# A change to a kernel

A Trainium2 kernel in raw Bass. Each change is traced through the code before it is run; then its result is given, and at the end why.

## The inputs

From the reference program:

~~~python
kernel_name = 'mk_lm_tower_d2_tok_ids2048_r4_48239a'
~~~

The reference program's inputs, by name, type and shape:

~~~text
x: int32 [8, 256]
L0_tok_Wq: float32 [4, 512, 128]
L0_tok_Wk: float32 [4, 512, 128]
L0_attn_Wr: float32 [2048, 512]
L0_attn_Wk: float32 [2048, 512]
L0_attn_Wv: float32 [2048, 512]
L0_attn_Wo: float32 [512, 2048]
L0_attn_time_decay: float32 [16, 128]
L0_attn_time_first: float32 [16, 128]
L0_attn_time_mix_k: float32 [1, 1, 512]
L0_attn_time_mix_v: float32 [1, 1, 512]
L0_attn_time_mix_r: float32 [1, 1, 512]
L0_ffn_w1: float32 [2048, 512]
L0_ffn_b1: float32 [2048]
L0_ffn_w2: float32 [512, 2048]
L0_ffn_b2: float32 [512]
L1_attn_Wq: float32 [512, 2048]
L1_attn_Wk: float32 [512, 2048]
L1_attn_Wv: float32 [512, 2048]
L1_attn_Wo: float32 [2048, 512]
L1_ffn_lut: float32 [16]
L1_ffn_gate_idx: int32 [1376, 512]
L1_ffn_up_idx: int32 [1376, 512]
L1_ffn_down_idx: int32 [512, 1376]
~~~

## The kernel

This version passes the check below. Parts that the changes do not touch are left out, as marked.

~~~python
from contextlib import ExitStack
import concourse.bass as bass
from concourse import mybir
ALU = mybir.AluOpType
ACT = mybir.ActivationFunctionType
AX = mybir.AxisListType
F32 = mybir.dt.float32
F16 = mybir.dt.float16
BF16 = mybir.dt.bfloat16
I32 = mybir.dt.int32
I16 = mybir.dt.int16
P = 128
B, S, D = 8, 256, 512
KT = D // P
NTOK = B * S
NT = NTOK // P
CH = 512
NC = NTOK // CH
TPC = CH // P
LAYERS = 4
HEADS = 16
FF = 2048
GLU = 1376
PW = 2048
# ... lines 25 to 27 left out
R_GROUPS = HEADS // RG
F_GROUPS = FF // (4 * P)
# ... lines 30 to 35 left out
WORK = 7430
DEC = 256
# ... lines 38 to 41 left out
RW_PIECES = 2 * R_GROUPS
RW_UNITS = NC * R_GROUPS
RW_SLOT = [(0, 3, 1, 2)[q % 4] for q in range(RW_UNITS - R_GROUPS)] + [(0, 3, 2)[q % 3] for q in range(R_GROUPS)]
P_RW = LAYERS // 2
# ... lines 46 to 50 left out
K_ID, K_MASK, K_IOTA, K_ROW, K_PET, K_PE = 0, 128, 256, 260, 772, 1796
N_CONST = K_PE + 2 * D
PASSES = ((0, 0), (0, 1), (1, 0))
def build(nc, a):
    with ExitStack() as ctx:
        def sb(name, shape, dt):
            return ctx.enter_context(nc.sbuf_tensor(name, shape, dt))
        def sem(name):
            return ctx.enter_context(nc.semaphore(name))
        h = sb("h", [P, NT, D], F32)
        planes = sb("planes", [P, 6, KT * NTOK], F16)
# ... lines 62 to 69 stand in the diff
        lutx = sb("lutx", [P, 8], I32)
        stat = sb("stat", [P, TPC, 6], F32)
        mv = sb("mv", [P, NT, 2], F32)
        rstd = sb("rstd", [P, NT], F32)
        half = sb("half", [P, TPC], F32)
        wsum = sb("wsum", [P, 8], F32)
# ... lines 76 to 79 left out
        work = sb("work", [P, WORK], F32)
        ps = ctx.enter_context(nc.psum_tensor("ps", [P, 8, 512], F32))
        dec_dram = a["glu_dec"]
        rw16 = nc.dram_tensor("rw16", (P, RW_PIECES, 2 * PW), F16, kind="Internal").ap()
        def w32(at, n):
            return work[:, at:at + n]
        def w16(at, n):
            return work[:, at:at + n // 2].bitcast(F16)
        def act_T(plane):
            return planes[:, plane, :].rearrange("p (k t) -> p k t", k=KT)
        tokT = [act_T(0), act_T(1)]
# ... lines 91 to 97 stand in the diff
        pT = [w16(1792 + i * 384, 768) for i in range(2)]
        b2row = planes[:, 4, :].bitcast(F32).rearrange("p (k t) -> p k t", k=KT)[:, 0:2, (NC - 1) * CH // 2:NC * CH // 2]
        tok_tmp = [w32(2560 + i * 512, 512) for i in range(4)]
        stg_full = [sem(f"stg_full{i}") for i in range(2)]
        consts_in, rest_in, b2_in = (sem(x) for x in (
            "consts_in", "rest_in", "b2_in"))
        w_ready = sem("w_ready")
        setup_done, abs_done, wsum_ps, scale_done, b2_added = (sem(x) for x in (
# ... lines 106 to 121 stand in the diff
            "mix_tmp", "mix_y", "mix_hi", "mix_lo"))
        r_ps, k2_ps, v_ps = (sem(x) for x in (
            "r_ps", "k2_ps", "v_ps"))
        r_sb, k_sb, kv_sb, scan_done, s_sb, o32_sb, o_hi, o_lo = (sem(x) for x in (
            "r_sb", "k_sb", "kv_sb", "scan_done", "s_sb", "o32_sb", "o_hi", "o_lo"))
        rw_hi, rw_lo, rw_out, rw_acc = (sem(x) for x in (
            "rw_hi", "rw_lo", "rw_out", "rw_acc"))
        rw_stored = [sem(f"rw_stored{i}") for i in range(2)]
# ... lines 130 to 146 left out
        te, ve, se, ge = nc.tensor, nc.vector, nc.scalar, nc.gpsimd
# ... lines 148 to 158 left out
        def pe_project(u, bank, done, w, x, between=None):
            for kt in range(KT):
                if kt == 1 and between is not None:
                    between()
                for n, (i, j) in enumerate(PASSES):
                    mm = te.matmul(ps[:, bank, :], w(i, kt), x(j, kt), start=(kt == 0 and n == 0),
                                   stop=(kt == KT - 1 and n == 2))
            mm.then_inc(done, 1)
        def pe_scores(pe, u):
            pe.wait_ge(q_split, u + 1)
            pe.wait_ge(k_split, u + 1)
            for b in range(2):
                t0 = b * S
# ... lines 172 to 182 stand in the diff
            for b in range(2):
                for i in range(3):
                    at = b * 384 + i * P
                    mm = te.transpose(ps[:, 4 + b, i * P:i * P + P], prob[:, at:at + P], ident[:, :])
            mm.then_inc(pT_ps, 1)
        def act_q(act, u):
            act.wait_ge(q_ps, u + 1)
            se.activation(qs[0], ps[:, 0, :], ACT.Copy, scale=SCALE).then_inc(q_hi, 1)
        def act_k(act, u):
            act.wait_ge(k_ps, u + 1)
            se.activation(ks[0], ps[:, 1, :], ACT.Copy).then_inc(k_hi, 1)
        def dve_q(dve, u):
            dve.wait_ge(q_hi, u + 1)
            ve.scalar_tensor_tensor(qs[1], ps[:, 0, :], SCALE, qs[0], ALU.mult, ALU.subtract).then_inc(q_split, 1)
        def dve_k(dve, u):
            dve.wait_ge(k_hi, u + 1)
# ... lines 199 to 204 stand in the diff
            act.wait_ge(row_max, u + 1)
            for b in range(2):
                se.activation(prob[:, b * 384:b * 384 + P], ps[:, 2, b * P:b * P + P], ACT.Exp,
                              bias=nmax[:, b:b + 1], accum_out=rsum[:, b:b + 1])
                last = se.activation(prob[:, b * 384 + P:b * 384 + 384], ps[:, 3, b * S:b * S + S], ACT.Exp,
                                     bias=nmax[:, 2 + b:3 + b], accum_out=rsum[:, 2 + b:3 + b])
            last.then_inc(exps, 1)
        def dve_norm(dve, u):
            dve.wait_ge(exps, u + 1)
            ve.reciprocal(rinv[:, :], rsum[:, :]).then_inc(inv_sum, 1)
            dve.wait_ge(inv_sum, u + 1)
            for b in range(2):
                x = prob[:, b * 384:b * 384 + P]
                ve.tensor_scalar(x, x, rinv[:, b:b + 1], None, ALU.mult)
                x = prob[:, b * 384 + P:b * 384 + 384]
                last = ve.tensor_scalar(x, x, rinv[:, 2 + b:3 + b], None, ALU.mult)
            last.then_inc(probs, 1)
        pT_view = ps[:, 4:6, 0:384]
        def act_pT(act, u):
            act.wait_ge(pT_ps, u + 1)
            se.activation(pT[0].rearrange("p (b k) -> p b k", b=2), pT_view, ACT.Copy).then_inc(pT_hi, 1)
        def dve_pT(dve, u):
# ... lines 227 to 281 stand in the diff
        def ln_bank(e):
            if 4 <= e < 48:
                return ps[:, 3 if e < 44 else 6, :]
            return ps[:, (6 if e < 4 else 4) + e % 2, :]
        def middle(plane, kt):
            at = kt * NTOK + CH
            return planes[:, plane, at:at + 2 * CH].bitcast(F32)
        def ln_dve_chunk(dve, f, c, chain):
            for j in range(TPC):
                ins = ve.bn_stats(stat[:, j, :], h[:, c * TPC + j, :])
# ... lines 292 to 330 left out
        def ln_chunk(eng, part, f, c):
            for j in range(TPC):
                part(eng, f, c, j)
        def last_pair(eng, p, pairs):
            return eng.If(p > pairs - 2)
        def first_pair(eng, p):
            return eng.If(p < 1)
# ... lines 338 to 348 left out
        def x_buf(c):
            at = w32(3584, 4 * 514) if c == 0 else stg_flat[:, 0:4 * 514]
            return at.rearrange("p (k b t) -> p k b t", k=KT, b=2)
# ... lines 352 to 606 left out
        def split(pool, k, before, dst, nth, n=PW):
# ... lines 608 to 617 left out
        FF_LAG, FF_BUF = 4, 6
# ... lines 619 to 747 left out
        MU = LAYERS * NC
        vT = [[planes[:, 4, (q * 2 + i) * 2048:(q * 2 + i) * 2048 + 2048].rearrange("p (t d) -> p t d", t=TPC) for i in range(2)] for q in range(2)]
        oH = [[[planes[:, 5, ((q * 4 + j) * 2 + i) * 512:((q * 4 + j) * 2 + i) * 512 + 512] for i in range(2)] for j in range(4)] for q in range(2)]
        VB, OB, FB = 7, 6, 7
        def mo_u(p, s, j):
            return p * 32 + MU + 4 * s + j
        def mo_q(pe, p, s, j, which, between=None):
# ... lines 755 to 782 left out
        TAIL_BANK = [FB, 0, 1, 2]
# ... lines 784 to 857 left out
        def mo_dve_acc(dve, p, s, tt, bank=FB):
# ... lines 859 to 956 left out
        def mix_dve(dve, c, kt):
            def lo(x):
                dve.wait_ge(mix_hi, x + 1)
                ve.tensor_tensor(mix_dst(x, 1), mix_out(x), mix_dst(x, 0), ALU.subtract).then_inc(mix_lo, 1)
# ... lines 961 to 967 left out
            for w in range(3):
# ... lines 969 to 971 left out
                col = (C_MR, C_MK, C_MV)[w] + kt
                ve.scalar_tensor_tensor(mix_out(e).rearrange("p (b t) -> p b t", b=2), mix_t(c, q % 2),
                                        par[:, col:col + 1], x[:, kt, :, 0:256], ALU.mult, ALU.add).then_inc(mix_y, 1)
                if w > 0:
                    lo(e - 1)
            lo(e)
        def mix_act(act, c, kt):
# ... lines 979 to 1082 stand in the diff
                    if s < 7:
                        nxt(eng, p, s + 1)
                    else:
# ... lines 1086 to 1111 stand in the diff
            sp.dma_start(tok_cols[:, CH:NTOK], a["tok_cols"][:, CH:NTOK]).then_inc(rest_in, 16)
            for i in range(1, LAYERS):
                if i >= 2:
                    sp.wait_ge(w_ready, i - 1)
                sp.dma_start(stg[:, i % 2, 0:1024], a["tok_w"][i]).then_inc(stg_full[i % 2], 16)
            def load_rw32(j):
                sp.dma_start(stg[:, 0, :], a["rw_w"][j]).then_inc(stg_full[0], 16)
            def load_ff(i):
                sp.dma_start(stg[:, i % 2, :], a["ff_w"][i]).then_inc(stg_full[i % 2], 16)
            def load_abs(i):
                sp.dma_start(stg[:, 1, :], a["ff_w"][i]).then_inc(stg_full[1], 16)
            sp.wait_ge(w_ready, LAYERS - 1)
# ... lines 1124 to 1148 stand in the diff
                g = q % R_GROUPS
                if RW_SLOT[q] < 2:
                    at = 8192 if RW_SLOT[q] == 0 else 0
                    dst = wa[:, at:at + 8192].rearrange("p (a n) -> p a n", a=2)
                    src = rw16[:, 2 * g:2 * g + 2, :]
                else:
                    x = 2 * RW_SLOT[q] - 2
                    dst = planes[:, x:x + 2, :].rearrange("p a (k t) -> p (a k) t", k=KT)[:, :, CH:3 * CH]
# ... lines 1157 to 1162 stand in the diff
                sp.wait_ge(dec_chain, i * DEC_OPS + 3 + 1)
                if i < DEC_BLOCKS - 1:
# ... lines 1165 to 1205 left out
            for i in range(6):
# ... lines 1207 to 1211 left out
                sp.wait_ge(w_ready, WR_GL + i - 1)
                sp.dma_start(stg[:, i % 2, 0:n], dec_dram[:, at:at + n]).then_inc(stg_full[i % 2], 16)
# ... lines 1214 to 1217 left out
            sp.wait_ge(out_sem, 16 * NC)
        @block.gpsimd
# ... lines 1220 to 1236 stand in the diff
            def slot_free(slot):
                last = max(q for q in range(RW_UNITS) if RW_SLOT[q] == slot)
                pool.wait_ge(rw_out, RG * (last + 1))
# ... lines 1240 to 1274 left out
            gl_w(1)
            for b in range(GDEC_BLOCKS):
# ... lines 1277 to 1292 stand in the diff
            rw_act_all(act)
            ff_act_all(act)
            act.wait_ge(g_lo, NF)
            act_q(act, MU)
            act_k(act, MU)
# ... lines 1298 to 1309 left out
        def _(dve):
            k = [0]
            def chain(ins):
# ... lines 1313 to 1319 stand in the diff
            ve.memset(wsc[:, :], 0.0).then_inc(rw_stored[1], 16)
            ve.memset(rsum[:, :], 0.0).then_inc(dec_out, 16)
            ve.memset(stat[:, :, :], 0.0).then_inc(dec_chain, 1)
# ... lines 1323 to 1371 stand in the diff
            for b in range(2):
                for x in (kv_buf, s_buf):
                    ins = ve.memset(x[:, b, 0:1], 0.0)
# ... lines 1375 to 1422 left out
                    gdec_step(t, 4 + j)
            for j in range(TPC):
# ... lines 1425 to 1436 stand in the diff
            ff_pe(pe)
            pe.wait_ge(ff_acc, TPC * NC)
            mo_v(pe, 0, 0, 0)
            pe_scores(pe, MU)
# ... lines 1441 to 1488 left out
    parts, at = [], 0
# ... lines 1490 to 1505 left out
    consts = np.concatenate([
        np.eye(P, dtype=f), np.where(i[None, :] > i[:, None], f(-1e30), f(0)),
        (i[:, None] + P * np.arange(KT)[None, :]).astype(f),
        np.broadcast_to(np.arange(D, dtype=f), (P, D)), flat(rows(enc.T, S)), flat(rows(enc, D))], axis=1)
# ... lines 1510 to 1522 left out
~~~

## The check

Each version is built for the chip and then run in the instruction-level simulator with its race detector on. The run must end, and the outputs must be finite and agree with the reference within bounds. A version can fail by a data race, a semaphore race, a deadlock, NaN or inf, wrong values, a read of memory that it has not written, or a refusal by the build. The simulator fills memory that was never written with NaN and refuses most reads of bytes that still belong to an earlier tile.

## Change 1, to the kernel above

~~~diff
--- before.py
+++ after.py
@@ -62,8 +62,7 @@
         wa = sb("wa", [P, 16384], F16)
         stg = sb("stg", [P, 2, PW], F32)
         ident = sb("ident", [P, P], F32)
-        identb = sb("identb", [P, P], BF16)
-        maskb = sb("maskb", [P, P], BF16)
+        causal = sb("causal", [P, P], F32)
         par = sb("par", [P, N_PAR], F32)
         wdec = sb("wdec", [P, HEADS], F32)
         wtmp = sb("wtmp", [P, HEADS], F32)
@@ -91,7 +90,7 @@
         def encR(half_, tt):
             at = (tt % TPC) * NTOK + (tt // TPC) * CH
             return planes[:, 2 + half_, at:at + D]
-        setup32 = planes[:, 4:6, :].rearrange("p a b -> p (a b)").bitcast(F32)
+        h_flat = h.rearrange("p t d -> p (t d)")
         qs = [w16(i * 256, CH) for i in range(2)]
         ks = [w16(512 + i * 256, CH) for i in range(2)]
         prob = w32(1024, 768)
@@ -106,16 +105,20 @@
             "setup_done", "abs_done", "wsum_ps", "scale_done", "b2_added"))
         dve_chain, act_chain, pool_chain, dec_chain = (sem(x) for x in (
             "dve_chain", "act_chain", "pool_chain", "dec_chain"))
-        enc32, enc_hi, enc_lo, enc_lo_rows = (sem(x) for x in (
-            "enc32", "enc_hi", "enc_lo", "enc_lo_rows"))
+        enc32, enc_hi, enc_lo, row32, row_hi, row_lo = (sem(x) for x in (
+            "enc32", "enc_hi", "enc_lo", "row32", "row_hi", "row_lo"))
+        ew_ps, ew_hi, ew_lo, p1_hi, p1_lo = (sem(x) for x in (
+            "ew_ps", "ew_hi", "ew_lo", "p1_hi", "p1_lo"))
+        pt_ps, pt_hi, pt_lo, pr_ps, pr_hi, pr_lo = (sem(x) for x in (
+            "pt_ps", "pt_hi", "pt_lo", "pr_ps", "pr_hi", "pr_lo"))
         q_ps, k_ps, q_hi, k_hi, q_split, k_split = (sem(x) for x in (
             "q_ps", "k_ps", "q_hi", "k_hi", "q_split", "k_split"))
-        scored, row_max, exps, inv_sum, probs = (sem(x) for x in (
-            "scored", "row_max", "exps", "inv_sum", "probs"))
+        scored, masked, row_max, exps, inv_sum, probs = (sem(x) for x in (
+            "scored", "masked", "row_max", "exps", "inv_sum", "probs"))
         pT_ps, pT_hi, pT_split = (sem(x) for x in (
             "pT_ps", "pT_hi", "pT_split"))
-        to_ps, to_hi, to_free = (sem(x) for x in (
-            "to_ps", "to_hi", "to_free"))
+        to_ps, to_free = (sem(x) for x in (
+            "to_ps", "to_free"))
         ln_stat, ln_rstd, ln_x_ready, ln_T, ln_hi, ln_done = (sem(x) for x in (
             "ln_stat", "ln_rstd", "ln_x_ready", "ln_T", "ln_hi", "ln_done"))
         mix_tmp, mix_y, mix_hi, mix_lo = (sem(x) for x in (
@@ -172,11 +175,9 @@
                 first = ps[:, 2, b * P:b * P + P]
                 second = ps[:, 3, b * S:b * S + S]
                 for n, (i, j) in enumerate(PASSES):
-                    te.matmul(first, qs[i][:, t0:t0 + P], ks[j][:, t0:t0 + P], start=(n == 0), stop=False)
-                te.matmul(first, identb[:, :], maskb[:, :], start=False, stop=True)
+                    te.matmul(first, qs[i][:, t0:t0 + P], ks[j][:, t0:t0 + P], start=(n == 0), stop=(n == 2))
                 for n, (i, j) in enumerate(PASSES):
-                    te.matmul(second, qs[i][:, t0 + P:t0 + S], ks[j][:, t0:t0 + S], start=(n == 0), stop=False)
-                mm = te.matmul(second[:, P:S], identb[:, :], maskb[:, :], start=False, stop=True)
+                    mm = te.matmul(second, qs[i][:, t0 + P:t0 + S], ks[j][:, t0:t0 + S], start=(n == 0), stop=(n == 2))
             mm.then_inc(scored, 1)
         def pe_transpose_probs(pe, u):
             pe.wait_ge(probs, u + 1)
@@ -199,6 +200,11 @@
             ve.tensor_tensor(ks[1], ps[:, 1, :], ks[0], ALU.subtract).then_inc(k_split, 1)
         def dve_max(dve, u):
             dve.wait_ge(scored, u + 1)
+            mask = causal.rearrange("p (b k) -> p b k", b=1).to_broadcast([P, 2, P])
+            for x in (ps[:, 2, 0:S].rearrange("p (b k) -> p b k", b=2), ps[:, 3, :].rearrange("p (b k) -> p b k", b=2)[:, :, P:S]):
+                ins = ve.tensor_tensor(x, x, mask, ALU.add)
+            ins.then_inc(masked, 1)
+            dve.wait_ge(masked, u + 1)
             ve.tensor_reduce(nmax[:, 0:2], ps[:, 2, 0:S].rearrange("p (b k) -> p b k", b=2), AX.X, ALU.max, negate=True)
             ve.tensor_reduce(nmax[:, 2:4], ps[:, 3, :].rearrange("p (b k) -> p b k", b=2), AX.X, ALU.max, negate=True).then_inc(row_max, 1)
         def act_exp(act, u):
@@ -227,55 +233,130 @@
             dve.wait_ge(pT_hi, u + 1)
             ve.tensor_tensor(pT[1].rearrange("p (b k) -> p b k", b=2), pT_view,
                              pT[0].rearrange("p (b k) -> p b k", b=2), ALU.subtract).then_inc(pT_split, 1)
-        def tok_project(pe, l, u, c, q, bank, done):
+        TOK = [(0, 0), (0, 1), (1, 0), (0, 2), (1, 1), (2, 0), (0, 3), (1, 2), (2, 1), (3, 0), (1, 3), (2, 2), (3, 1), (2, 3), (3, 2), (3, 3)]
+        def nth(l, c, layers):
+            return sum(x in layers for x, _ in TOK[:TOK.index((l, c)) + 1])
+        OUT_AT = [TOK.index((LAYERS - 1, c)) + 1 for c in range(NC)]
+        def outs_before(u):
+            return TPC * sum(x < u for x in OUT_AT)
+        LN_UNIT = OUT_AT[0] + 2
+        TOK_W = wa[:, 8192:16384].rearrange("p (i l q k d) -> p i l q k d", i=2, l=LAYERS, q=2, k=KT)
+        def chunk_rows(half_, c, which):
+            return act_T(4 + half_)[:, which:which + 3:2, c * CH:c * CH + 384]
+        def p_rows(half_, c, b):
+            return act_T(4 + half_)[:, 2 * b, c * CH:c * CH + 384]
+        def p_cols(half_, c, b):
+            return act_T(4 + half_)[:, 2 * b + 1, c * CH:c * CH + 384]
+        def ew_tile(l, half_, tt):
+            at = l % 2 * 8192 + tt * 512 + half_ * 256
+            return h16[:, at:at + 256]
+        def ew_pair(l, half_, c, b):
+            at = l % 2 * 8192 + (c * TPC + 2 * b) * 512
+            return h16[:, at:at + 1024].rearrange("p (t i d) -> p t i d", t=2, i=2)[:, :, half_, :]
+        h16 = h_flat.bitcast(F16)
+        def tok_project0(pe, u, c, q, bank, done):
             if q == 0:
-                pe.wait_ge(enc_lo, 4 * (c + 1))
-                if c == 0:
-                    pe.wait_ge(w_ready, l + 1)
-            base = 8192
-            def w(i, kt):
-                at = base + i * 4096 + q * 512 + kt * P
-                if isinstance(l, int):
-                    return wa[:, at + l * 1024:at + l * 1024 + P]
-                return wa[:, bass.ds(l * 1024 + at, P)]
-            pe_project(u, bank, done, w, lambda j, kt: tokT[j][:, kt, c * CH:c * CH + CH])
-        TOK_OUT = [("T", i) for i in range(KT)] + [("R", i) for i in (1, 0, 3, 2)]
-        TOK_BANK = [0, 1, 6, 7] * 2
-        def tok_out_mm(pe, u, c, last_layer):
+                pe.wait_ge(enc_lo, KT * (c + 1))
+                pe.wait_ge(w_ready, 1)
+            pe_project(u, bank, done, lambda i, kt: TOK_W[:, i, 0, q, kt, :], lambda j, kt: tokT[j][:, kt, c * CH:c * CH + CH])
+        def tok_project(pe, u):
+            l, c = TOK[u]
+            if u > OUT_AT[0]:
+                pe.wait_ge(to_free, outs_before(u - 1))
+            if l == 0:
+                tok_project0(pe, u, c, 0, 0, q_ps)
+                tok_project0(pe, u, c, 1, 1, k_ps)
+                return
+            if l == 1:
+                pe.wait_ge(pT_split, TOK.index((0, c)) + 1)
+            else:
+                pe.wait_ge(pt_lo, nth(l - 1, c, (1, 2, 3)))
+            pe.wait_ge(ew_lo, 2 * nth(l - 1, c, (0, 1, 2)))
+            for q, done in ((0, q_ps), (1, k_ps)):
+                for b in range(2):
+                    for n, (i, j) in enumerate(PASSES):
+                        te.matmul(ps[:, q, b * S:b * S + S], ew_tile(l, i, c * TPC + 2 * b)[:, q * P:q * P + P],
+                                  p_cols(j, c, b)[:, 0:S], start=(n == 0), stop=False)
+                    for n, (i, j) in enumerate(PASSES):
+                        mm = te.matmul(ps[:, q, b * S + P:b * S + S], ew_tile(l, i, c * TPC + 2 * b + 1)[:, q * P:q * P + P],
+                                       p_cols(j, c, b)[:, S:384], start=False, stop=(n == 2))
+                mm.then_inc(done, 1)
+        def tok_ew(pe, u, b):
+            l, c = TOK[u]
+            k = nth(l, c, (0, 1, 2)) - 1
+            if b == 0:
+                pe.wait_ge(enc_lo, KT * (c + 1))
+                pe.wait_ge(w_ready, l + 2)
+                if outs_before(u + 1) > 0:
+                    pe.wait_ge(to_free, outs_before(u + 1))
+                if u > LN_UNIT:
+                    pe.wait_ge(ln_done, TPC)
+                if u > 0 and nth(*TOK[u - 1], (1, 2)) > 0:
+                    pe.wait_ge(pr_lo, nth(*TOK[u - 1], (1, 2)))
+            if k > 0:
+                pe.wait_ge(ew_lo, 2 * k - 1 + b)
+            for z in range(2):
+                tt = c * TPC + 2 * b + z
+                for kt in range(KT):
+                    for n, (i, j) in enumerate(PASSES):
+                        mm = te.matmul(ps[:, 6 + b, z * S:z * S + S].rearrange("p (q d) -> p q d", q=2),
+                                       tokT[j][:, kt, tt * P:tt * P + P], TOK_W[:, i, l + 1, :, kt, :],
+                                       start=(kt == 0 and n == 0), stop=(kt == KT - 1 and n == 2))
+            mm.then_inc(ew_ps, 1)
+        def tok_pt(pe, u):
+            l, c = TOK[u]
             pe.wait_ge(pT_split, u + 1)
-            pe.wait_ge(enc_lo_rows, 4 * (c + 1))
-            outs = TOK_OUT[4:] if last_layer else TOK_OUT
-            for n, (kind, i) in enumerate(outs):
-                bank = TOK_BANK[n]
-                pe.wait_ge(to_free, (96 + 4 * c + n + 1) if last_layer else u * 8 + n + 1)
-                if kind == "T":
-                    for b in range(2):
-                        k0 = c * TPC + 2 * b
-                        for m, (x, y) in enumerate(PASSES):
-                            te.matmul(ps[:, bank, b * S:b * S + S], encR(x, k0)[:, i * P:i * P + P],
-                                      pT[y][:, b * 384:b * 384 + S], start=(m == 0), stop=False)
-                        for m, (x, y) in enumerate(PASSES):
-                            mm = te.matmul(ps[:, bank, b * S + P:b * S + S], encR(x, k0 + 1)[:, i * P:i * P + P],
-                                           pT[y][:, b * 384 + S:b * 384 + 384], start=False, stop=(m == 2))
-                else:
-                    b, late = i // 2, i % 2
-                    k0 = c * TPC + 2 * b
-                    terms = [(k0, P if late else 0)] + ([(k0 + 1, S)] if late else [])
-                    for z, (kk, at) in enumerate(terms):
-                        for m, (x, y) in enumerate(PASSES):
-                            mm = te.matmul(ps[:, bank, :], pT[y][:, b * 384 + at:b * 384 + at + P], encR(x, kk),
-                                           start=(z == 0 and m == 0), stop=(z == len(terms) - 1 and m == 2))
+            if l == 1:
+                pe.wait_ge(p1_lo, nth(0, c, (0,)))
+            else:
+                pe.wait_ge(pr_lo, nth(l - 1, c, (1, 2)))
+            for b in range(2):
+                at, t0 = ps[:, 4 + b, :], b * 384
+                for n, (x, y) in enumerate(PASSES):
+                    te.matmul(at[:, 0:S], p_rows(x, c, b)[:, 0:P], pT[y][:, t0:t0 + S], start=(n == 0), stop=False)
+                for n, (x, y) in enumerate(PASSES):
+                    te.matmul(at[:, P:S], p_rows(x, c, b)[:, P:S], pT[y][:, t0 + S:t0 + 384], start=False, stop=(n == 2))
+                for n, (x, y) in enumerate(PASSES):
+                    mm = te.matmul(at[:, S:384], p_rows(x, c, b)[:, S:384], pT[y][:, t0 + S:t0 + 384], start=(n == 0), stop=(n == 2))
+            mm.then_inc(pt_ps, 1)
+        def tok_pr(pe, u):
+            l, c = TOK[u]
+            for b in range(2):
+                pe.wait_ge(ew_lo, 2 * nth(l, c, (0, 1, 2)) - 1 + b)
+                at, t0 = ps[:, 6 + b, :], b * 384
+                for n, (x, y) in enumerate(PASSES):
+                    te.matmul(at[:, P:384], pT[y][:, t0 + S:t0 + 384], p_rows(x, c, b)[:, P:384], start=(n == 0), stop=False)
+                for n, (x, y) in enumerate(PASSES):
+                    te.matmul(at[:, P:S], pT[y][:, t0 + P:t0 + S], p_rows(x, c, b)[:, 0:P], start=False, stop=(n == 2))
+                for n, (x, y) in enumerate(PASSES):
+                    mm = te.matmul(at[:, 0:P], pT[y][:, t0:t0 + P], p_rows(x, c, b)[:, 0:P], start=(n == 0), stop=(n == 2))
+            mm.then_inc(pr_ps, 1)
+        TOK_OUT = [1, 3, 0, 2]
+        def tok_out(pe, c):
+            u = OUT_AT[c]
+            if c == 0:
+                pe.wait_ge(row_lo, NT)
+            if c > 1:
+                pe.wait_ge(ln_done, TPC)
+            pe.wait_ge(ew_lo, 2 * nth(*TOK[u - 1], (0, 1, 2)))
+            pe.wait_ge(pr_lo, nth(*TOK[u - 1], (1, 2)))
+            pe.wait_ge(pt_lo, nth(LAYERS - 1, c, (1, 2, 3)))
+            for n, i in enumerate(TOK_OUT):
+                b, late = i // 2, i % 2
+                if TPC * c + n >= 2:
+                    pe.wait_ge(to_free, TPC * c + n - 1)
+                k0 = c * TPC + 2 * b
+                terms = [(k0, P if late else 0)] + ([(k0 + 1, S)] if late else [])
+                for z, (kk, at) in enumerate(terms):
+                    for m, (x, y) in enumerate(PASSES):
+                        mm = te.matmul(ps[:, 6 + n % 2, :], p_cols(y, c, b)[:, at:at + P], encR(x, kk),
+                                       start=(z == 0 and m == 0), stop=(z == len(terms) - 1 and m == 2))
                 mm.then_inc(to_ps, 1)
-        def tok_dst(c, n, half_):
-            kind, i = TOK_OUT[n]
-            if kind == "T":
-                return tokT[half_][:, i, c * CH:c * CH + CH]
-            return encR(half_, c * TPC + i)
         def ln_x(e):
             if 4 <= e < 16:
                 return middle(*((0, 2), (0, 3), (1, 0), (1, 1))[e % 4]).rearrange("p (k t) -> p k t", k=2)
             if e < 32:
-                x = planes[:, 4 + e % 4 // 2, :].bitcast(F32).rearrange("p (k t) -> p k t", k=KT)
+                x = planes[:, (0 if e < 4 else 4) + e % 4 // 2, :].bitcast(F32).rearrange("p (k t) -> p k t", k=KT)
                 at = ((NC - 1) * CH if e < 16 else 0) // 2
                 return x[:, 2 * (e % 2):2 * (e % 2) + 2, at:at + CH // 2]
             return w32(5382 + e % 4 * 512, 512).rearrange("p (k t) -> p k t", k=2)
@@ -979,104 +1060,181 @@
             for e in range(12 * c + 3 * kt, 12 * c + 3 * kt + 3):
                 act.wait_ge(mix_y, e + 1)
                 se.activation(mix_dst(e, 0), mix_out(e), ACT.Copy).then_inc(mix_hi, 1)
-        MIX_AT = [(), (0,), (1,), (2, 3)]
-        def rw_split_act(act, l, c):
-            k, half_ = c % 2, wa[:, c % 2 * 2 * PW:c % 2 * 2 * PW + PW]
-            act.wait_ge(stg_full[0], l * 64 + 16 * (P_RW + c + 1))
-            act.wait_ge(rw_stored[k], l * 32 + 16 * (c // 2 + 1))
-            se.activation(half_, stg[:, 0, :], ACT.Copy).then_inc(rw_hi, 1)
+        def rw_split_act(act, j):
+            act.wait_ge(stg_full[0], 16 * (P_RW + j + 1))
+            act.wait_ge(rw_stored[j % 2], 16 * (j // 2 + 1))
+            se.activation(wa[:, j % 2 * 2 * PW:j % 2 * 2 * PW + PW], stg[:, 0, :], ACT.Copy).then_inc(rw_hi, 1)
         def rw_split_pool(pool, j):
             pool.wait_ge(rw_hi, j + 1)
             at = j % 2 * 2 * PW
             for x in range(0, PW, CH):
                 ins = ge.tensor_tensor(wa[:, at + PW + x:at + PW + x + CH], stg[:, 0, x:x + CH], wa[:, at + x:at + x + CH], ALU.subtract)
             ins.then_inc(rw_lo, 1)
-        def tok_pe(pe, l, c, nxt):
-            u = l * 4 + c
-            if nxt is not None:
-                pe.wait_ge(to_free, 96 + 4 * c + 2 if isinstance(l, int) else u * 8 + 2)
-                tok_project(pe, nxt[0], u + 1, nxt[1], 0, 0, q_ps)
-                tok_project(pe, nxt[0], u + 1, nxt[1], 1, 1, k_ps)
-            pe_transpose_probs(pe, u)
-            if isinstance(l, int) and c == 1:
-                ln_chunk(pe, ln_pe, 0, 0)
-            if nxt is not None:
-                pe_scores(pe, u + 1)
-            if isinstance(l, int) and c == 1:
-                pe.wait_ge(ln_done, 4)
-            tok_out_mm(pe, u, c, isinstance(l, int) and l == LAYERS - 1)
-        def tok_act(act, l, c, nxt):
-            u = l * 4 + c
-            last = isinstance(l, int) and l == LAYERS - 1
-            if nxt is not None:
-                act_q(act, u + 1)
-                act_k(act, u + 1)
-            act_pT(act, u)
-            if last and c == 1:
-                ln_chunk(act, mix_act_copy, 0, 0)
-            def out(n):
-                act.wait_ge(to_ps, u * 8 + n + 1)
-                se.activation(tok_dst(c, n, 0), ps[:, TOK_BANK[n], :], ACT.Copy).then_inc(to_hi, 1)
-            if not last:
-                out(0), out(1)
-            if nxt is not None:
-                act_exp(act, u + 1)
-            if not last:
-                for n in range(2, 8):
-                    out(n)
+        COLS_AT = {0: 2, 3: 3}
+        ROWS_AT = {4: (0, 1, 2), 5: (3, 4, 5), 6: (6, 7, 8), 7: (9, 10, 11), 8: (12, 13), 9: (14, 15)}
+        MIX_AT = {LN_UNIT + kt: kt for kt in range(KT)}
+        assert LN_UNIT + KT == LAYERS * NC
+        def tok_pe(pe):
+            tok_project0(pe, 0, 0, 0, 0, q_ps)
+            tok_project0(pe, 0, 0, 1, 1, k_ps)
+            pe_scores(pe, 0)
+            for u, (l, c) in enumerate(TOK):
+                if u < MU - 1:
+                    tok_project(pe, u + 1)
+                if u in OUT_AT:
+                    tok_out(pe, OUT_AT.index(u))
+                if l < LAYERS - 1:
+                    tok_ew(pe, u, 0)
+                if u > 0:
+                    if TOK[u - 1][0] > 0:
+                        pe.wait_ge(pt_lo, nth(*TOK[u - 1], (1, 2, 3)))
+                    else:
+                        pe.wait_ge(pT_split, u)
+                pe_transpose_probs(pe, u)
+                if u == LN_UNIT:
+                    pe.wait_ge(pr_lo, nth(*TOK[u - 1], (1, 2)))
+                    pe.wait_ge(ew_lo, 2 * nth(*TOK[u - 1], (0, 1, 2)))
+                    ln_chunk(pe, ln_pe, 0, 0)
+                if u < MU - 1:
+                    pe_scores(pe, u + 1)
+                if l < LAYERS - 1:
+                    tok_ew(pe, u, 1)
+                if l > 0:
+                    tok_pt(pe, u)
+                if l in (1, 2):
+                    tok_pr(pe, u)
+            tok_out(pe, NC - 1)
+        def tok_act_out(act, c):
+            for n, i in enumerate(TOK_OUT):
+                act.wait_ge(to_ps, TPC * c + n + 1)
+                se.activation(h[:, c * TPC + i, :], ps[:, 6 + n % 2, :], ACT.Copy).then_inc(to_free, 1)
+        def tok_act_ew(act, u, b):
+            l, c = TOK[u]
+            act.wait_ge(ew_ps, 2 * nth(l, c, (0, 1, 2)) - 1 + b)
+            se.activation(ew_pair(l + 1, 0, c, b), ps[:, 6 + b, :].rearrange("p (t d) -> p t d", t=2), ACT.Copy).then_inc(ew_hi, 1)
+        def cols_act(act, c):
+            for n in range(KT * c, KT * c + KT):
+                act.wait_ge(enc32, n + 1)
+                se.activation(tokT[0][:, n % KT, c * CH:c * CH + CH], tok_tmp[n % 4], ACT.Copy).then_inc(enc_hi, 1)
+        def tok_act(act):
+            cols_act(act, 0), cols_act(act, 1)
+            act_q(act, 0)
+            act_k(act, 0)
+            act_exp(act, 0)
+            for u, (l, c) in enumerate(TOK):
+                if u < MU - 1:
+                    act_q(act, u + 1)
+                    act_k(act, u + 1)
+                if u in OUT_AT:
+                    tok_act_out(act, OUT_AT.index(u))
+                if l < LAYERS - 1:
+                    tok_act_ew(act, u, 0)
+                if l == 0:
+                    act.wait_ge(probs, u + 1)
+                    se.activation(chunk_rows(0, c, 0), prob.rearrange("p (b k) -> p b k", b=2), ACT.Copy).then_inc(p1_hi, 1)
+                    act.wait_ge(pT_ps, u + 1)
+                    se.activation(chunk_rows(0, c, 1), pT_view, ACT.Copy).then_inc(pT_hi, 1)
+                    act.wait_ge(p1_lo, nth(0, c, (0,)))
+                else:
+                    act_pT(act, u)
+                if u == LN_UNIT:
+                    ln_chunk(act, mix_act_copy, 0, 0)
+                if u < MU - 1:
+                    act_exp(act, u + 1)
+                if l < LAYERS - 1:
+                    tok_act_ew(act, u, 1)
+                if l > 0:
+                    act.wait_ge(pt_ps, nth(l, c, (1, 2, 3)))
+                    se.activation(chunk_rows(0, c, 1), pT_view, ACT.Copy).then_inc(pt_hi, 1)
+                if l in (1, 2):
+                    act.wait_ge(pr_ps, nth(l, c, (1, 2)))
+                    se.activation(chunk_rows(0, c, 0), ps[:, 6:8, 0:384], ACT.Copy).then_inc(pr_hi, 1)
+                if u in COLS_AT:
+                    cols_act(act, COLS_AT[u])
+                for r in ROWS_AT.get(u, ()):
+                    act.wait_ge(row32, r + 1)
+                    se.activation(encR(0, r), tok_tmp[r % 4], ACT.Copy).then_inc(row_hi, 1)
+                if u in MIX_AT:
+                    mix_act(act, 0, MIX_AT[u])
+                rw_split_act(act, u)
+                if u % 2 == 0:
+                    k = u // 2
+                    act.wait_ge(stg_full[1], 16 * (LAYERS // 2 + k + 1))
+                    col = k % 2 * 4 + k // 2
+                    se.activation(stg[:, 1, :], stg[:, 1, :], ACT.Abs, accum_out=wsum[:, col:col + 1]).then_inc(abs_done, 1)
+            tok_act_out(act, NC - 1)
+        def tok_dve_ew(dve, u, b):
+            l, c = TOK[u]
+            dve.wait_ge(ew_hi, 2 * nth(l, c, (0, 1, 2)) - 1 + b)
+            ve.tensor_tensor(ew_pair(l + 1, 1, c, b), ps[:, 6 + b, :].rearrange("p (t d) -> p t d", t=2),
+                             ew_pair(l + 1, 0, c, b), ALU.subtract).then_inc(ew_lo, 1)
+        def cols_dve(dve, c):
+            def lo(n):
+                dve.wait_ge(enc_hi, n + 1)
+                ve.tensor_tensor(tokT[1][:, n % KT, c * CH:c * CH + CH], tok_tmp[n % 4], tokT[0][:, n % KT, c * CH:c * CH + CH],
+                                 ALU.subtract).then_inc(enc_lo, 1)
+            for n in range(KT * c, KT * c + KT):
+                if n >= 4:
+                    dve.wait_ge(enc_lo, n - 3)
+                kt = n % KT
+                ve.scalar_tensor_tensor(tok_tmp[n % 4].rearrange("p (b t) -> p b t", b=2),
+                                        tok_cols[:, c * CH:c * CH + CH].rearrange("p (b t) -> p b t", b=2), iota[:, kt:kt + 1],
+                                        peT[:, kt:kt + 1, :].to_broadcast([P, 2, S]), ALU.is_equal, ALU.add).then_inc(enc32, 1)
+                if kt > 0:
+                    lo(n - 1)
+            lo(KT * c + KT - 1)
+        def rows_dve(dve, r):
+            if r < 4:
+                dve.wait_ge(enc_lo, NT - 3 + r)
             else:
-                for n in range(4):
-                    i = TOK_OUT[4 + n][1]
-                    act.wait_ge(to_ps, 96 + 4 * c + n + 1)
-                    se.activation(h[:, c * TPC + i, :], ps[:, TOK_BANK[n], :], ACT.Copy).then_inc(to_free, 1)
-            if last:
-                for kt in MIX_AT[c]:
-                    mix_act(act, 0, kt)
-            rw_split_act(act, l, c)
-            if c < 2:
-                act.wait_ge(stg_full[1], l * 32 + 16 * (LAYERS // 2 + c + 1))
-                se.activation(stg[:, 1, :], stg[:, 1, :], ACT.Abs, accum_out=wabs(l, c)).then_inc(abs_done, 1)
-        def wabs(l, k):
-            return wsum[:, k * 4 + l:k * 4 + l + 1] if isinstance(l, int) else wsum[:, bass.ds(l + k * 4, 1)]
-        def tok_dve(dve, l, c, nxt, chain):
-            u = l * 4 + c
-            last = isinstance(l, int) and l == LAYERS - 1
-            if nxt is not None:
-                dve_q(dve, u + 1)
-                dve_k(dve, u + 1)
-            if last and c == 1:
-                ln_chunk(dve, ln_dve_x, 0, 0)
-            dve_pT(dve, u)
-            if nxt is not None:
-                dve_max(dve, u + 1)
-            def out(n):
-                dve.wait_ge(to_hi, u * 8 + n + 1)
-                ve.tensor_tensor(tok_dst(c, n, 1), ps[:, TOK_BANK[n], :], tok_dst(c, n, 0), ALU.subtract).then_inc(to_free, 1)
-            if not last:
-                for n in range(4):
-                    out(n)
-            if nxt is not None:
-                dve_norm(dve, u + 1)
-            if not last:
-                for n in range(4, 8):
-                    out(n)
-            else:
-                for kt in MIX_AT[c]:
-                    mix_dve(dve, 0, kt)
-                if c == 0:
-                    dve.wait_ge(to_free, 4 + 96 + 4)
+                dve.wait_ge(row_lo, r - 3)
+            ve.scalar_tensor_tensor(tok_tmp[r % 4], row, tok_rows[:, r:r + 1], pe_rows[:, r % 2, :], ALU.is_equal, ALU.add).then_inc(row32, 1)
+        def tok_dve(dve, chain, setup):
+            cols_dve(dve, 0)
+            setup()
+            cols_dve(dve, 1)
+            dve_q(dve, 0)
+            dve_k(dve, 0)
+            dve_max(dve, 0)
+            dve_norm(dve, 0)
+            for u, (l, c) in enumerate(TOK):
+                if u < MU - 1:
+                    dve_q(dve, u + 1)
+                    dve_k(dve, u + 1)
+                if l < LAYERS - 1:
+                    tok_dve_ew(dve, u, 0)
+                if l == 0:
+                    dve.wait_ge(p1_hi, nth(0, c, (0,)))
+                    ve.tensor_tensor(chunk_rows(1, c, 0), prob.rearrange("p (b k) -> p b k", b=2), chunk_rows(0, c, 0),
+                                     ALU.subtract).then_inc(p1_lo, 1)
+                    dve.wait_ge(pT_hi, u + 1)
+                    ve.tensor_tensor(chunk_rows(1, c, 1), pT_view, chunk_rows(0, c, 1), ALU.subtract).then_inc(pT_split, 1)
+                else:
+                    dve_pT(dve, u)
+                if u < MU - 1:
+                    dve_max(dve, u + 1)
+                    dve_norm(dve, u + 1)
+                if l < LAYERS - 1:
+                    tok_dve_ew(dve, u, 1)
+                if l > 0:
+                    dve.wait_ge(pt_hi, nth(l, c, (1, 2, 3)))
+                    ve.tensor_tensor(chunk_rows(1, c, 1), pT_view, chunk_rows(0, c, 1), ALU.subtract).then_inc(pt_lo, 1)
+                if l in (1, 2):
+                    dve.wait_ge(pr_hi, nth(l, c, (1, 2)))
+                    ve.tensor_tensor(chunk_rows(1, c, 0), ps[:, 6:8, 0:384], chunk_rows(0, c, 0), ALU.subtract).then_inc(pr_lo, 1)
+                if u in COLS_AT:
+                    cols_dve(dve, COLS_AT[u])
+                for r in ROWS_AT.get(u, ()):
+                    rows_dve(dve, r)
+                if u == OUT_AT[0]:
+                    dve.wait_ge(to_free, TPC)
                     ln_dve_chunk(dve, 0, 0, chain)
-        def tower(eng, body, encode=None, before_last=None):
-            with eng.Fori(0, LAYERS - 1) as l:
-                for c in range(NC):
-                    body(eng, l, c, (l, c + 1) if c < NC - 1 else (l + 1, 0))
-                    if c < 2 and encode is not None:
-                        with first_pair(eng, l):
-                            encode(NC - 1, c)
-            if before_last is not None:
-                before_last()
-            for c in range(NC):
-                body(eng, LAYERS - 1, c, (LAYERS - 1, c + 1) if c < NC - 1 else None)
+                if u == OUT_AT[0] + 1:
+                    dve.wait_ge(row_lo, NT)
+                    ve.memset(x_buf(0)[:, :, :, 0:1], 0.0).then_inc(setup_done, 1)
+                    ln_chunk(dve, ln_dve_x, 0, 0)
+                if u in MIX_AT:
+                    mix_dve(dve, 0, MIX_AT[u])
         def steps8(eng, pairs, own, nxt):
             with eng.Fori(0, pairs) as p:
                 for s in range(8):
@@ -1086,26 +1244,24 @@
                         with eng.If(p < pairs - 1):
                             nxt(eng, p + 1, 0)
                     own(eng, p, s)
-        row = setup32[:, 0:D]
-        peT = setup32[:, D:D + KT * S].rearrange("p (k t) -> p k t", k=KT)
-        pe_rows = setup32[:, D + KT * S:D + KT * S + 2 * D].rearrange("p (a d) -> p a d", a=2)
-        tok_cols = setup32[:, 2560:2560 + NTOK].bitcast(I32)
-        tok_rows_i = setup32[:, 4608:4624].bitcast(I32)
-        tok_rows = setup32[:, 4624:4640]
+        peT = h_flat[:, 3072:4096].rearrange("p (k t) -> p k t", k=KT)
+        tok_cols = h_flat[:, 1024:3072].bitcast(I32)
+        row = w32(4608, D)
+        tok_rows_i = work[:, 5120:5136].bitcast(I32)
+        tok_rows = work[:, 5136:5152]
+        pe_rows = w32(6144, 2 * D).rearrange("p (a d) -> p a d", a=2)
         ones = w32(7200, P)
         mask32 = work[:, 6000:6132]
         iota = work[:, 6128:6132]
-        def enc_dst(e, half_):
-            c, n = e // 8, e % 8
-            return tokT[half_][:, n, c * CH:c * CH + CH] if n < 4 else encR(half_, c * TPC + n - 4)
         block = ctx.enter_context(nc.Block())
         @block.sync
         def _(sp):
             sp.dma_start(mask32, a["consts"][:, P:P + 132]).then_inc(consts_in, 16)
-            sp.dma_start(setup32[:, 0:1536], a["consts"][:, K_ROW:K_ROW + 1536]).then_inc(consts_in, 16)
+            sp.dma_start(peT.rearrange("p k t -> p (k t)"), a["consts"][:, K_PET:K_PET + KT * S]).then_inc(consts_in, 16)
             sp.dma_start(tok_cols[:, 0:CH], a["tok_cols"][:, 0:CH]).then_inc(consts_in, 16)
             sp.dma_start(stg[:, 0, 0:1024], a["tok_w"][0]).then_inc(stg_full[0], 16)
-            sp.dma_start(setup32[:, 1536:2560], a["consts"][:, K_ROW + 1536:K_ROW + 2560]).then_inc(rest_in, 16)
+            sp.dma_start(row, a["consts"][:, K_ROW:K_ROW + D]).then_inc(rest_in, 16)
+            sp.dma_start(pe_rows.rearrange("p a d -> p (a d)"), a["consts"][:, K_PE:K_PE + 2 * D]).then_inc(rest_in, 16)
             sp.dma_start(tok_rows_i, a["tok_rows"]).then_inc(rest_in, 16)
             sp.dma_start(ident[:, :], a["consts"][:, 0:P]).then_inc(rest_in, 16)
             sp.dma_start(par[:, :], a["par"]).then_inc(rest_in, 16)
@@ -1124,25 +1280,28 @@
             load_rw32(0)
             sp.wait_ge(w_ready, LAYERS)
             load_abs(0)
-            for j in range(RW_PIECES):
+            def store_rw(j):
                 sp.wait_ge(rw_lo, j + 1)
                 sp.dma_start(rw16[:, j, :], wa[:, j % 2 * 2 * PW:(j % 2 + 1) * 2 * PW]).then_inc(rw_stored[j % 2], 16)
-                if j < RW_PIECES - 1:
-                    load_rw32(j + 1)
-                if j % 4 < 2 and j // 4 * 2 + j % 4 < 2 * F_GROUPS - 1:
-                    i = j // 4 * 2 + j % 4
-                    sp.wait_ge(abs_done, i + 1)
-                    load_abs(i + 1)
+            for j in range(RW_PIECES - 1):
+                store_rw(j)
+                load_rw32(j + 1)
+                if j % 2 == 0 and j // 2 < 2 * F_GROUPS - 1:
+                    sp.wait_ge(abs_done, j // 2 + 1)
+                    load_abs(j // 2 + 1)
             def load_rw(q):
                 if q < 2:
-                    sp.wait_ge(k_ps, MU)
+                    if q == 0:
+                        sp.wait_ge(ew_ps, 2 * (MU - NC))
+                    else:
+                        sp.wait_ge(to_ps, 3 * TPC)
                     sp.wait_ge(rw_stored[0], 16 + 16 * (q + 1))
                     sp.wait_ge(rw_stored[1], 16 + 16 * (q + 1))
                 elif q == 2:
                     for k in range(2):
                         sp.wait_ge(rw_stored[k], 16 + 16 * (RW_PIECES // 2))
                 elif q == 3:
-                    sp.wait_ge(to_free, 4 + 96 + 16)
+                    sp.wait_ge(to_ps, NT)
                 else:
                     before = max(x for x in range(q) if RW_SLOT[x] == RW_SLOT[q])
                     sp.wait_ge(rw_out, RG * (before + 1))
@@ -1157,6 +1316,7 @@
                     src = rw16[:, 2 * g:2 * g + 2, :].rearrange("p a (k t) -> p (a k) t", k=KT)
                 sp.dma_start(dst, src).then_inc(rw_in[RW_SLOT[q]], 16)
             load_rw(0), load_rw(1)
+            store_rw(RW_PIECES - 1)
             def load_idx(i):
                 sp.dma_start(dec_idx, a["glu_idx"][:, i * DEC:i * DEC + DEC]).then_inc(idx_in, 16)
             def store_dec(i):
@@ -1220,17 +1380,15 @@
         def _(pool):
             def tok_split(i):
                 split(pool, i % 2, i // 2, [wa[:, 8192 + x * 4096 + i * 1024:8192 + x * 4096 + i * 1024 + 1024] for x in range(2)], i, 1024)
-            def enc_low_rows(c):
-                for n in range(TPC):
-                    e = 8 * c + 4 + n
-                    pool.wait_ge(enc_hi, e + 1)
-                    ge.tensor_tensor(enc_dst(e, 1), tok_tmp[e % 4], enc_dst(e, 0), ALU.subtract).then_inc(enc_lo_rows, 1)
-            tok_split(0), enc_low_rows(0), enc_low_rows(1), tok_split(1), tok_split(2)
-            enc_low_rows(2), tok_split(3), rw_split_pool(pool, 0), enc_low_rows(3)
-            for j in range(1, RW_PIECES):
-                if j == RW_PIECES - NC:
+            for i in range(LAYERS):
+                tok_split(i)
+            for u in range(MU):
+                for r in ROWS_AT.get(u, ()):
+                    pool.wait_ge(row_hi, r + 1)
+                    ge.tensor_tensor(encR(1, r), tok_tmp[r % 4], encR(0, r), ALU.subtract).then_inc(row_lo, 1)
+                if u == OUT_AT[0]:
                     ln_pool_chunk(pool, 0, 0)
-                rw_split_pool(pool, j)
+                rw_split_pool(pool, u)
             def ffn_piece(g, k):
                 dst = weight_slot("ffn", g)[:, k * PW:k * PW + PW]
                 ternary(pool, k, P_FF[k] + g, k, dst, 2 * g + k)
@@ -1277,16 +1435,7 @@
                 gdec_pool_split(pool, b)
         @block.scalar
         def _(act):
-            def encode(c, part):
-                for e in range(8 * c + 4 * part, 8 * c + 4 * part + 4):
-                    act.wait_ge(enc32, e + 1)
-                    se.activation(enc_dst(e, 0), tok_tmp[e % 4], ACT.Copy).then_inc(enc_hi, 1)
-            encode(0, 0), encode(0, 1), encode(1, 0), encode(1, 1)
-            act_q(act, 0)
-            act_k(act, 0)
-            encode(2, 0), encode(2, 1)
-            act_exp(act, 0)
-            tower(act, tok_act, encode)
+            tok_act(act)
             se.activation(wtmp[:, :], par[:, C_DECAY:C_DECAY + HEADS], ACT.Exp).then_inc(act_chain, 1)
             act.wait_ge(act_chain, 1)
             se.activation(wdec[:, :], wtmp[:, :], ACT.Exp, scale=-1.0).then_inc(act_chain, 1)
@@ -1313,7 +1462,7 @@
                 k[0] += 1
                 ins.then_inc(dve_chain, 1)
                 dve.wait_ge(dve_chain, k[0])
-            ve.memset(ones, 1.0).then_inc(to_free, 4)
+            ve.memset(ones, 1.0)
             ve.memset(wsum[:, :], 0.0).then_inc(wo_ps, 4)
             ve.memset(half[:, :], -0.5).then_inc(wo_acc, 2)
             ve.memset(nmax[:, :], 0.0).then_inc(rw_stored[0], 16)
@@ -1323,49 +1472,18 @@
             ve.memset(mv[:, :, :], 0.0).then_inc(mw_ps, 8)
             ve.memset(rstd[:, :], 0.0).then_inc(mw_acc, 8)
             def setup():
-                dve.wait_ge(rest_in, 80)
+                dve.wait_ge(rest_in, 96)
                 lut = par[:, C_LUT:C_LUT + 16].bitcast(I32).rearrange("p (j b) -> p j b", b=2)
                 ve.tensor_tensor(lutx[:, :], lut[:, :, 0], lut[:, :, 1], ALU.bitwise_xor)
-                ve.tensor_copy(identb[:, :], ident[:, :])
-                ve.tensor_copy(maskb[:, :], mask32[:, 0:P])
+                ve.tensor_copy(causal[:, :], mask32[:, 0:P])
                 chain(ve.tensor_copy(tok_rows, tok_rows_i))
-            def enc_low(e):
-                dve.wait_ge(enc_hi, e + 1)
-                ve.tensor_tensor(enc_dst(e, 1), tok_tmp[e % 4], enc_dst(e, 0), ALU.subtract).then_inc(enc_lo, 1)
-            def encode(c, part):
-                for e in range(8 * c + 4 * part, 8 * c + 4 * part + 4):
-                    n = e % 8
-                    if e == 4:
-                        setup()
-                    if e >= 4:
-                        dve.wait_ge(enc_lo if n >= 4 else enc_lo_rows, (e - 4) // 8 * 4 + (e - 4) % 4 + 1)
-                    if n < 4:
-                        for b in range(2):
-                            ins = ve.scalar_tensor_tensor(tok_tmp[e % 4][:, b * S:b * S + S], tok_cols[:, c * CH + b * S:c * CH + b * S + S],
-                                                          iota[:, n:n + 1], peT[:, n, :], ALU.is_equal, ALU.add)
-                    else:
-                        tt = c * TPC + n - 4
-                        ins = ve.scalar_tensor_tensor(tok_tmp[e % 4], row, tok_rows[:, tt:tt + 1], pe_rows[:, tt % 2, :],
-                                                      ALU.is_equal, ALU.add)
-                    ins.then_inc(enc32, 1)
-                    if 0 < n < 4:
-                        enc_low(e - 1)
-                if part == 0:
-                    enc_low(8 * c + 3)
             dve.wait_ge(consts_in, 48)
-            encode(0, 0), encode(0, 1), encode(1, 0), encode(1, 1)
-            dve_q(dve, 0)
-            dve_k(dve, 0)
-            encode(2, 0), encode(2, 1)
-            dve_max(dve, 0)
-            dve_norm(dve, 0)
-            tower(dve, lambda *x: tok_dve(*x, chain), encode,
-                  lambda: ve.memset(x_buf(0)[:, :, :, 0:1], 0.0).then_inc(setup_done, 1))
+            tok_dve(dve, chain, setup)
             dve.wait_ge(wsum_ps, 1)
             chain(ve.tensor_reduce(wsc[:, 0:2], ps[:, 7, 0:8].rearrange("p (w g) -> p w g", w=2), AX.X, ALU.add))
             chain(ve.tensor_scalar(wsc[:, 2:4], wsc[:, 0:2], 1.0 / (FF * D), 1e-8, ALU.mult, ALU.max))
             ve.reciprocal(wsc[:, 4:6], wsc[:, 2:4]).then_inc(scale_done, 1)
-            dve.wait_ge(to_free, 4 + 96 + 16)
+            dve.wait_ge(to_free, NT)
             dve.wait_ge(rw_lo, RW_PIECES)
             dve.wait_ge(abs_done, 2 * F_GROUPS)
             ve.memset(x_buf(1)[:, :, :, 0:1], 0.0).then_inc(setup_done, 1)
@@ -1425,12 +1543,9 @@
                 accumulate(dve, O_GL + 44 + j, 6 + j % 2, 12 + j)
         @block.tensor
         def _(pe):
-            tok_project(pe, 0, 0, 0, 0, 0, q_ps)
-            tok_project(pe, 0, 0, 0, 1, 1, k_ps)
-            pe_scores(pe, 0)
-            tower(pe, tok_pe)
+            tok_pe(pe)
             pe.wait_ge(abs_done, 2 * F_GROUPS)
-            pe.wait_ge(to_free, 4 + 96 + 16)
+            pe.wait_ge(to_free, NT)
             te.matmul(ps[:, 7, 0:8], ones, wsum[:, :], start=True, stop=True).then_inc(wsum_ps, 1)
             pe.wait_ge(scale_done, 1)
             rw_pe(pe)
~~~

### Trace

1. Hunks in order.
 - Allocation: `identb` and `maskb` go, `causal` [128,128] F32 comes.
 - `setup32` (planes 4,5) goes and `h_flat` comes.
 - Semaphores: row, ew, p1, pt and pr families are added, along with `masked`. `to_hi` and `enc_lo_rows` go.
 - `pe_scores` loses its mask matmuls, and `dve_max` adds the mask in banks 2 and 3.
 - Token functions: `TOK`, `OUT_AT`, `tok_ew` (banks 6,7), `tok_pt` (4,5), `tok_pr` (6,7), `tok_out` (6,7), with ew tiles kept in `h`.
 - `ln_x`: for e < 4 the planes become 0,1 instead of 4,5.
 - ACT, DVE, PE and Pool token loops are unrolled over 16 units.
 - Setup views move to `h_flat` and `work`. SP loads, `load_rw` waits and `store_rw` change.
 - Initial `to_free` increment goes, `rest_in` becomes 96, and the final waits become `to_free >= NT`.

2. Constants by hand. `TOK` indices: 0 (0,0), 1 (0,1), 2 (1,0), 3 (0,2), 4 (1,1), 5 (2,0), 6 (0,3), 7 (1,2), 8 (2,1), 9 (3,0), 10 (1,3), 11 (2,2), 12 (3,1), 13 (2,3), 14 (3,2), 15 (3,3). `OUT_AT` = [10, 13, 15, 16], `LN_UNIT` = 12, and `MIX_AT` covers 12 to 15. The assert holds, since 12+4 = 16.

3. Space and operands. `identb` plus `maskb` were 256+256 bytes per partition and `causal` is 512, so there is no growth. The mask add takes one PSUM input and one SBUF input and writes fp32. The Trainium skill's PSUM page allows one PSUM tensor input and a 4-byte write. The reduce follows `dve.wait_ge(masked, u + 1)`. Legal and ordered.

4. Setup loads. `rest_in` receives row, pe_rows, tok_rows, ident, par and tok_cols rest: 6 × 16 = 96, matching the wait. `consts_in` gets three, which is 48. `row` is at 4608..5120, tok_rows 5120..5152, pe_rows 6144..7168 and ones 7200..7328. None overlaps `tok_tmp` at 2560..4608.

5. Do ew tiles in `h` hit `tok_cols` (1024..3072) or `peT` (3072..4096)? Layer-2 ew of chunk c covers fp32 words c*1024..+1024 and is written by unit (1,c). Unit 4 writes 1024..2048 after chunks 0 and 1 are encoded. Unit 7 writes 2048..3072 and unit 10 writes 3072..4096. The last column encoding is `COLS_AT` 3:3, at unit 3. ACT waits `enc32` there, so the reads precede its writes.

6. Do outputs in `h` hit live ew tiles? Chunk 0 output fills 0..2048 at iteration 10, and layer-2 tiles of chunks 0,1 were last read by projects 5 and 8. Chunk 1 fills 2048..4096 at iteration 13, where the last reader is project 13, issued in iteration 12. Chunk 2 fills 4096..6144 at iteration 15, where projects 9 and 12 are past. Chunk 3 comes last. These close through `act.wait_ge(to_ps, ...)`, as matmuls complete in program order.

7. PSUM banks 6 and 7. `tok_ew` at u=10 waits `to_free` 4. At u=13 it waits `outs_before(14)` = 8, and `ln_done` 4 as u > 12. `tok_pr` waits the matching `ew_lo`. `tok_out` c=0 waits `ew_lo` and `pr_lo` of unit 9, and its third output waits `to_free` 1. Banks 4 and 5: the transpose for u waits `pt_lo` or `pT_split` of u-1. Sound.

8. `prob`. For l=0, ACT waits `p1_lo` before the next exp, and also `pT_ps`. Neither DVE nor PE is still reading then. For l>0, `act_pT` waits `pT_ps`.

9. `load_rw(0)` writes `wa[8192:16384]` after `ew_ps` 24, so all weight reads are past. `load_rw(1)` writes planes 4,5 columns 512..1536 after `to_ps` 12, when chunks 1 and 2 are finished. `store_rw(7)` and the later stores keep their order, and the final one is issued after both loads. Its `rw_stored` need for q=0 is 32 and for q=1 is 48. Each parity receives 16 initially plus its stores, and seven stores give 80 and 64. No cycle.

10. The removed increment: `ones` is read by PE after `abs_done` and `to_free`. PE has also waited on many later DVE increments such as `row_max`-derived `probs`, all following the memset in the DVE queue. Closed by `pe.wait_ge(probs, u + 1)`.

11. Is the new home of `ln_x` free? `x = planes[:, (0 if e < 4 else 4) + e % 4 // 2, :].bitcast(F32).rearrange("p (k t) -> p k t", k=KT)` has t = 1024 fp32, and `at` = 3*512//2 = 768. So e = 0,1 take plane 0, k 0..3, fp32 columns 768..1024, and e = 2,3 take plane 1. In F16 units that is columns 1536..2048 of each k. `tokT = [act_T(0), act_T(1)]` has chunk 3 at exactly c*CH = 1536..2048. The normalised rows therefore replace the hi and lo encodings of chunk 3 completely.

12. Who reads tokT chunk 3 after that? DVE runs `ln_chunk(dve, ln_dve_x, 0, 0)` at u == OUT_AT[0]+1 = 11. The body of `ln_dve_x` is left out. But `ln_x` is the x buffer, e counts token tiles, and e < 4 has LN banks 6,7, which match the `ln_done` and bank waits around `LN_UNIT`. Unit 13 is (2,3) with l = 2 < 3, so PE calls `tok_ew(pe, 13, 0)` and `tok_ew(pe, 13, 1)`. They read `tokT[j][:, kt, tt * P:tt * P + P]` with tt = 12..15, columns 1536..2048. Nothing re-encodes chunk 3, since `cols_dve(dve, 3)` ran at unit 3 only. The encoding is gone when this reader arrives.

13. Is that a race? Unit 10's (1,3) reads of chunk 3 precede the DVE write, because DVE took `ew_hi` for unit 10. Unit 13's reads come after `pe.wait_ge(ln_done, TPC)`, and after PE's LN transposes at unit 12. Both sides are ordered, so the detector has nothing here. Only the content is wrong.

14. What content? Each fp32 LN value is read as two fp16 halves. The low half is fp32 mantissa bits, whose five fp16 exponent bits are all ones in about 1 of 32 words. Over 2048 fp32 words per partition, many halves are fp16 NaN or inf. They feed a contraction over 128 partitions, so about half the entries of banks 6,7, those of the low-half columns, become NaN. `ew_pair(3, ...)` for chunk 3 becomes NaN, then project 15 gives NaN q and k for (3,3). Exp and normalisation keep NaN, and `tok_out(pe, 3)` writes it to `h`.

15. Weighing. The remaining waits, banks and buffers traced above hold. The fault in steps 11 to 14 occurs on every schedule: chunk 3's encoding is overwritten at unit 11 and read at unit 13. It is ordered, so no race is expected first. Bit reinterpretation makes NaN or inf the likelier sign than finite wrong values. The forecast is a non-finite value; what remains uncertain is the hidden body of `ln_dve_x`.

Verdict before the run: it produces NaN or inf (chance of passing: 14 in 100).

### Result

The version produced NaN or inf.

~~~text
NonfiniteError: planes has 319 nan elements, 1.947021484375%
~~~

## Trying a fix

Step 12 found this. 319 / 0.01947021484375 is 16384, one 128 by 128 stationary tile of `tokT` in `tok_ew` at unit 13, where fp32 halves suggest roughly 256. `ln_x` must leave chunk 3; chunk 0 of planes 0 and 1 has its last encoding read at unit 5.

~~~diff
--- before.py
+++ after.py
@@ -358,6 +358,5 @@
             if e < 32:
                 x = planes[:, (0 if e < 4 else 4) + e % 4 // 2, :].bitcast(F32).rearrange("p (k t) -> p k t", k=KT)
-                at = ((NC - 1) * CH if e < 16 else 0) // 2
-                return x[:, 2 * (e % 2):2 * (e % 2) + 2, at:at + CH // 2]
+                return x[:, 2 * (e % 2):2 * (e % 2) + 2, 0:CH // 2]
             return w32(5382 + e % 4 * 512, 512).rearrange("p (k t) -> p k t", k=2)
         def ln_bank(e):
~~~

Unit 5 is the last `tok_ew` of chunk 0, and DVE has taken its `ew_hi` before writing the rows after unit 11, so the buffer is free and chunk 3 stays intact. Tiles from 16 up keep their place. The new risk is the left-out `mix_dst`, which likely reuses chunk 0; its writes should need all four transposed tiles first, so the rows are read by then. A second hidden fault is the other doubt. Chance of passing: 81 in 100.

The patched version passed the check.

The run confirms that freeing chunk 3 of `tokT` lets the check pass; the patched version was not run on a chip. It cures the fault, adds no order and gives up no part of the change. The pass does not show where the left-out `mix_dst` writes: that it reuses chunk 0 only after all four transposed tiles exist was a guess. No second place with the slip shows in the printed lines.

## Why change 1 failed

The deciding rule comes from the code: an encoding in `tokT` must survive until the last `tok_ew` of its chunk. The message names neither instruction nor tile, so the first tile of unit 13 is likely, not shown.

Before the change the same column offset stood with planes 4 and 5, where no `tokT` encoding lies. A chip would compute with the same destroyed operands.

The trace in hindsight. The forecast was right. Steps 11 and 12 decided it.

Step 9 is false in "seven stores give 80 and 64". Sixteen pieces are split, by `rw_split_act(act, u)` over 16 units, so 15 stores precede the last: 8 even and 7 odd, giving 144 and 128. The waits of 32 and 48 are still met.

Step 7 is false in "`ew_lo` and `pr_lo` of unit 9": unit 9 is (3, 0) and raises neither. The counts, 18 and 5, end with unit 8.

Step 12 rested on the left-out body of `ln_dve_x`; the result and the pass of the patched version, which changes only where those rows lie, bear its reading out. The spread into banks and `h` in step 14 was not reached. Step 14 also names the wrong writer: `tok_out(pe, 3)` writes only PSUM banks 6 and 7, and `tok_act_out(act, NC - 1)` copies them to `h`.

To carry over. When a scratch view is moved to another plane with its column offset kept, convert the offset to the element size of the data living there and list every later reader of those columns. A new schedule that reads an encoding in several layers keeps it live until its last unit.
